# A change to a kernel

A Trainium2 kernel in raw Bass. Each change is traced through the code before it is run; then its result is given, and at the end why.

## The inputs

From the reference program:

~~~python
kernel_name = 'mk_gps_d1_gnn_r8_35c801'
~~~

The reference program's inputs, by name, type and shape:

~~~text
x: float32 [6250, 256]
src: int32 [200000]
dst: int32 [200000]
edge_type_20: int32 [200000]
edge_weight1: float32 [200000, 1]
L0_gnn_weight: float32 [20, 256, 256]
L0_mix_Wqkv: float32 [768, 256]
L0_mix_bqkv: float32 [768]
L0_mix_Wproj: float32 [256, 256]
L0_mix_bproj: float32 [256]
L0_mix_temperature: float32 [1, 8, 1, 1]
L0_ffn_W1: float32 [256, 1024]
L0_ffn_b1: float32 [1024]
L0_ffn_Wg: float32 [1024, 8]
L0_ffn_bg: float32 [8]
L0_ffn_Wd: float32 [8, 1024, 256]
L0_ffn_bd: float32 [8, 256]
~~~

## The kernel

This version passes the check below. Parts that the changes do not touch are left out, as marked.

~~~python
from contextlib import ExitStack
import numpy as np
import concourse.bass as bass
from concourse import mybir
# ... lines 5 to 10 stand in the diff
N, C = 6250, 256
KC = C // P
TILES = (N + P - 1) // P
NPAD = TILES * P
LAST = N - (TILES - 1) * P
LN_EPS = 1e-5
E, RELS = 200000, 20
GE = 4
GROUP = GE * P
WIN = 64
GPT = 4
GROUPS = 2 * GPT * TILES
CHUNKS = (GROUPS + P - 1) // P
COLS = GROUPS * GE
FULL_G, REST_E = E // GROUP, E % GROUP
WINDOWS = (N + WIN - 1) // WIN
AGG = N + WIN
assert GROUPS * GROUP >= E and FULL_G // P == CHUNKS - 1
HEADS, D = 8, 32
DV = D + 1
SHIFTS = D // 2
PAIRS = HEADS * SHIFTS * D
PT = PAIRS // P
# ... lines 34 to 38 left out
HID, EXP = 1024, 8
HC = HID // P
def after(eng, sem, value):
    if isinstance(value, int) and value <= 0:
        return
    eng.wait_ge(sem, value)
class Chain:
    def __init__(self, eng, sem, per=0):
        self.eng, self.sem, self.per, self.n, self.base = eng, sem, per, 0, 0
    def start(self, done):
        self.base, self.n = done * self.per, 0
    def end(self):
        assert self.n == self.per, (self.n, self.per)
    def mark(self, ins):
        self.n += 1
        ins.then_inc(self.sem, 1)
        return self.n
    def wait(self, n=None):
        self.eng.wait_ge(self.sem, self.base + (self.n if n is None else n))
    def __call__(self, ins):
        self.mark(ins)
        self.wait()
def loop(eng, body, first=1, last=TILES):
    body(first)
# ... lines 63 to 68 stand in the diff
    def __enter__(self):
        self.ctx.__enter__()
        return self
    def __exit__(self, *a):
        return self.ctx.__exit__(*a)
    def sb(self, name, shape, dt=F32):
        return self.ctx.enter_context(self.nc.sbuf_tensor(name, shape, dt))
    def ps(self, name, shape):
        return self.ctx.enter_context(self.nc.psum_tensor(name, shape, F32))
    def sem(self, name):
        return self.ctx.enter_context(self.nc.semaphore(name))
    def sems(self, name, n):
# ... lines 81 to 93 stand in the diff
        span = s.sb("e_span", [P, CHUNKS])
        wide = s.sb("e_wide", [P, 1])
        turned = s.ps("e_turned", [P, 2, GE, P])
        rows = s.ps("e_rows", [1, CHUNKS, P])
        count = s.ps("e_count", [1, 1])
        padded, loaded, ident_ready = s.sem("padded"), s.sem("loaded"), s.sem("ident_ready")
        ready, rows_ready, turned_sem, emptied = s.sem("ready"), s.sem("rows_ready"), s.sem("turned"), s.sem("emptied")
        steps = s.sem("dve_steps")
        block = s.block()
        named = {"src": src, "rel": rel, "dst": dst}
        def load(eng, out, a):
            eng.dma_start(out[:, 0:CHUNKS - 1, :],
                          a[0:(CHUNKS - 1) * P * GROUP].rearrange("(c g e) -> g c e", g=P, e=GROUP)).then_inc(loaded, 16)
            tail(eng, out[:, CHUNKS - 1, :], a)
        def tail(eng, out, a):
            g0, g1 = (CHUNKS - 1) * P, FULL_G
            eng.dma_start(out[0:g1 - g0, :], a[g0 * GROUP:g1 * GROUP].rearrange("(g e) -> g e", e=GROUP)).then_inc(loaded, 16)
            eng.dma_start(out[g1 - g0:g1 - g0 + 1, 0:REST_E], a[g1 * GROUP:E].rearrange("(g e) -> g e", g=1)).then_inc(loaded, 16)
        @block.sync
        def _(sp):
            sp.wait_ge(padded, 5)
            for k in ("dst", "src", "rel"):
# ... lines 116 to 121 stand in the diff
                nc.gpsimd.memset(raw[k][:, CHUNKS - 1, :], 0).then_inc(padded, 1)
            nc.gpsimd.memset(raw["dst"][:, CHUNKS - 1, :], N - 1).then_inc(padded, 1)
            nc.gpsimd.memset(top[:], 0).then_inc(padded, 1)
            nc.gpsimd.memset(nrm[:, CHUNKS - 1, :], 0.0).then_inc(padded, 1)
            nc.gpsimd.memset(keep.ident[:], 0.0).then_inc(ident_ready, 1)
            pool.wait_ge(ident_ready, 1)
            nc.gpsimd.affine_select(out=keep.ident[:], in_=keep.ident[:], compare_op=ALU.not_equal, fill=1.0,
                                    base=0, pattern=[[-1, P]], channel_multiplier=1).then_inc(ident_ready, 1)
# ... lines 130 to 136 stand in the diff
            v.wait_ge(loaded, 16 * 14)
            step.mark(nc.vector.tensor_copy(dstf[:], raw["dst"][:]))
            step.mark(nc.vector.tensor_copy(topf[:], top[:]))
            step.mark(nc.vector.tensor_scalar(idx[:], raw["src"][:], float(RELS), None, ALU.mult))
            step.wait()
            step.mark(nc.vector.tensor_tensor(idx[:], idx[:], raw["rel"][:], ALU.add))
            step.mark(nc.vector.tensor_reduce(low[:], dstf[:], AX_X, ALU.min))
            step.mark(nc.vector.tensor_reduce(high[:, 0:CHUNKS - 1], dstf[:, 0:CHUNKS - 1, :], AX_X, ALU.max))
            step.mark(nc.vector.tensor_reduce(high[:, CHUNKS - 1:CHUNKS], topf[:], AX_X, ALU.max))
            step.wait()
            step.mark(nc.vector.tensor_tensor(span[:], high[:], low[:], ALU.subtract))
            for c in range(CHUNKS):
                step.mark(nc.vector.tensor_scalar(dstf[:, c, :], dstf[:, c, :], low[:, c:c + 1], None, ALU.subtract))
            step.wait()
            step(nc.vector.tensor_scalar(span[:], span[:], float(WIN), None, ALU.is_ge))
            nc.vector.tensor_reduce(wide[:], span[:], AX_X, ALU.add).then_inc(ready, 1)
            v.wait_ge(rows_ready, 1)
            nc.vector.tensor_copy(keep.base[:], rows[:].rearrange("o c g -> o (c g)")[:, 0:GROUPS]).then_inc(emptied, 1)
            nc.vector.tensor_copy(keep.far[:], count[:]).then_inc(emptied, 1)
            n = 0
            for out in (keep.winT, keep.idxT, keep.nrmT):
                for c in range(CHUNKS):
                    g = min(P, GROUPS - c * P)
                    v.wait_ge(turned_sem, n + 1)
                    nc.vector.tensor_copy(out[:, c * P * GE:(c * P + g) * GE].rearrange("p (g j) -> p j g", j=GE),
                                          turned[:, n % 2, :, 0:g]).then_inc(emptied, 1)
                    n += 1
# ... lines 164 to 170 stand in the diff
            n = 0
            for a in (dstf, idx, nrm):
                for c in range(CHUNKS):
                    after(pe, emptied, n + 1 if n >= 2 else 0)
                    for j in range(GE):
                        last = nc.tensor.transpose(turned[:, n % 2, j, :], a[:, c, j * P:(j + 1) * P], keep.ident[:])
                    last.then_inc(turned_sem, 1)
# ... lines 178 to 271 stand in the diff
            with eng.Fori(1, TILES // 2) as i:
# ... lines 273 to 329 stand in the diff
        self.nc, self.keep, self.table, self.first = nc, keep, table, first
        self.counted = counted
        k = f"g_{tag}"
        self.rows = s.sb(f"{k}_rows", [P, GPT, GE, C])
        self.where = s.sb(f"{k}_where", [P, GPT, GE], I32)
        self.hot = s.sb(f"{k}_hot", [P, GPT, GE, WIN])
        self.node_regs = [nc.vector.alloc_register(f"{k}_node{j}") for j in range(GPT)]
        self.sum = s.ps(f"{k}_sum", [P, 2, 512])
        self.where_ready, self.pool_go = s.sem("where_ready"), s.sem("pool_go")
        self.equal_ready = s.sem("equal_ready")
        self.gathered = s.sems("gathered", GPT)
        self.hot_ready = s.sem("hot_ready")
        self.summed = s.sem("summed")
        self.added = s.sem("added")
    def cols(self, at, j=0, n=GPT * GE):
        return bass.ds((at - 1) * (GPT * GE) + (self.first + j) * GE, n)
    def pool_fetch(self, pool, i, at=None):
        at = i if at is None else at
        for j in range(GPT):
# ... lines 349 to 354 left out
            for t in range(GE):
                self.nc.gpsimd.indirect_dma_start(
                    self.rows[:, j, t, :], None, self.table,
                    bass.IndirectOffsetOnAxis(ap=self.where[:, j, t:t + 1], axis=0)).then_inc(self.gathered[j], 16)
    def vector_hot(self, v, i, at=None):
# ... lines 360 to 368 left out
        self.nc.vector.tensor_tensor(hot, hot, cols(self.keep.nrmT), ALU.mult).then_inc(self.hot_ready, 1)
        v.load(self.node_regs, self.keep.base[0:1, bass.ds((at - 1) * GPT + self.first, GPT)])
    def tensor_sum(self, pe, i, j):
# ... lines 372 to 379 left out
        last.then_inc(self.summed, 1)
    def vector_add(self, v, i, j):
        v.wait_ge(self.summed, GPT * (i - 1) + (j + 1))
        after(v, self.added, GPT * (i - 1) + j)
        node = v.snap(self.node_regs[j], min_val=0, max_val=N)
        self.nc.vector.tensor_tensor(self.keep.aggT[:, :, bass.ds(node, WIN)], self.keep.aggT[:, :, bass.ds(node, WIN)],
                                     self.sum[:, j % 2, 0:KC * WIN].rearrange("p (k w) -> p k w", w=WIN),
                                     ALU.add).then_inc(self.added, 1)
def heads(a, n):
    return a.rearrange("p (h d) -> p h d", d=n)
HP = HEADS // 2
DV2 = 2 * DV
RES = 2 * D
def pair_features(nc, out, z, hp, ready):
    a = z[:, 2 * hp:2 * hp + 2, :]
    part = a.ap[0]
    shifted = bass.AP(a.tensor, a.offset, [part, (DW, 2), (1, SHIFTS), (1, D)])
    plain = bass.AP(a.tensor, a.offset, [part, (DW, 2), (0, SHIFTS), (1, D)])
    n = 2 * SHIFTS * D
    nc.vector.tensor_tensor(out[:, hp * n:(hp + 1) * n].rearrange("p (h s d) -> p h s d", s=SHIFTS, d=D),
                            plain, shifted, ALU.mult).then_inc(ready, 1)
def rest_features(nc, out, z, ready):
    nc.vector.tensor_tensor(out[:, :, 0:D], z[:, :, 0:D], z[:, :, SHIFTS:DW], ALU.mult).then_inc(ready, 1)
    nc.vector.tensor_copy(out[:, :, D:RES], z[:, :, 0:D]).then_inc(ready, 1)
def root_inverse(nc, step, inv, sd, ss):
    step(nc.vector.reciprocal(inv[:], sd[:]))
# ... lines 406 to 413 stand in the diff
        xT = s.sb("m_xT", [P, KC, P])
        kv = s.sb("m_kv", [P, 2 * C])
        sq = s.sb("m_sq", [P, C])
        ss, sd, inv = (s.sb(f"m_{n}", [P, HEADS]) for n in ("ss", "sd", "inv"))
        kd = s.sb("m_kd", [P, HEADS, DW])
        kk = s.sb("m_kk", [P, PAIRS])
        kr = s.sb("m_kr", [P, HEADS, RES + 1])
        v1 = s.sb("m_v1", [P, HEADS, DV])
        proj = s.ps("m_proj", [P, 512])
        acc = s.ps("m_acc", [P, HP + 1, 512])
        x_ready, projected, kv_ready, squared = s.sem("x_ready"), s.sem("projected"), s.sem("kv_ready"), s.sem("squared")
        ss_ready, sd_ready, feats_ready, v_ready, multiplied = (s.sem(n) for n in (
            "ss_ready", "sd_ready", "feats_ready", "v_ready", "multiplied"))
        pairsT = s.sb("m_pairsT", [P, HP, 512])
        restT = s.sb("m_restT", [P, HP, 2 * RES])
        oneT = s.sb("m_oneT", [P, HP])
        zeroed, steps, kd_ready, emptied, turned = (s.sem(n) for n in ("zeroed", "dve_steps", "kd_ready", "emptied", "turned"))
        block = s.block()
        @block.gpsimd
        def _(pool):
            nc.gpsimd.memset(v1[:], 1.0).then_inc(zeroed, 1)
            nc.gpsimd.memset(kr[:], 1.0).then_inc(zeroed, 1)
            for a in (pairsT, restT, oneT, keep.mom, keep.momw):
                nc.gpsimd.memset(a[:], 0.0).then_inc(zeroed, 1)
            loop(pool, lambda i: g.pool_fetch(pool, i))
        @block.scalar
        def _(act):
            def tile(t):
                act.wait_ge(kv_ready, t)
                nc.scalar.activation(sq[:], kv[:, 0:C], ACT.Square).then_inc(squared, 1)
                act.wait_ge(ss_ready, t)
                nc.scalar.activation(sd[:], ss[:], ACT.Sqrt).then_inc(sd_ready, 1)
# ... lines 446 to 452 left out
        def _(v):
            step = Chain(v, steps, 5)
            def fix(t):
                after(v, projected, t - 1)
                nc.vector.tensor_scalar(xT[:], keep.xnT[:, :, bass.ds((t - 1) * P, P)], 1.0, None,
                                        ALU.mult).then_inc(x_ready, 1)
            def norm(t):
# ... lines 460 to 462 left out
                nc.vector.tensor_tensor(kv[:], proj[:], keep.bias_qkv[:, C:3 * C], ALU.add).then_inc(kv_ready, 1)
                v.wait_ge(squared, t)
                step(nc.vector.tensor_reduce(ss[:], heads(sq[:], D), AX_X, ALU.add))
                nc.vector.tensor_scalar(ss[:], ss[:], ROOT_EPS * ROOT_EPS, None, ALU.max).then_inc(ss_ready, 1)
                v.wait_ge(sd_ready, t)
                root_inverse(nc, step, inv, sd, ss)
                scaled = inv[:].rearrange("p (h o) -> p h o", o=1)
                for a, n in ((0, D), (D, SHIFTS)):
                    last = nc.vector.scalar_tensor_tensor(out=kd[:, :, a:a + n], in0=heads(kv[:, 0:C], D)[:, :, 0:n],
# ... lines 472 to 479 left out
            nc.vector.memset(keep.aggT[:], 0.0).then_inc(zeroed, 1)
# ... lines 481 to 486 left out
            def body(i):
# ... lines 488 to 493 left out
                for hp in range(HP):
                    if not is_last(i):
                        v.wait_ge(multiplied, HP * (i - 1) + (hp + 1))
# ... lines 497 to 499 left out
            v.wait_ge(multiplied, HP * TILES)
            for h2 in range(2):
                rows = slice(64 * h2, 64 * h2 + DV)
                rest = acc[rows, HP, 0:HP * (RES + 1)].rearrange("p (a f) -> p a f", f=RES + 1)
                nc.vector.tensor_copy(pairsT[rows], acc[rows, 0:HP, :]).then_inc(emptied, 1)
                nc.vector.tensor_copy(restT[rows, :, h2 * RES:(h2 + 1) * RES], rest[:, :, 0:RES]).then_inc(emptied, 1)
                nc.vector.tensor_copy(oneT[rows, :], rest[:, :, RES]).then_inc(emptied, 1)
            v.wait_ge(turned, 1)
            for h2 in range(2):
                src = slice(64 * h2, 64 * h2 + DV)
                dst = slice(DV * h2, DV * h2 + DV)
# ... lines 511 to 520 left out
        def _(pe):
            def project(t):
                pe.wait_ge(x_ready, t)
# ... lines 524 to 527 left out
            def multiply(i, hp):
                first = isinstance(i, int) and i == 1
                m = LAST if is_last(i) else P
                pe.wait_ge(feats_ready, 3 * HP * (i - 1) + 3 * (hp + 1))
                pe.wait_ge(v_ready, HP * (i - 1) + (hp + 1))
# ... lines 533 to 543 left out
            def body(i):
                for hp in range(HP):
                    multiply(i, hp)
                    if hp == 0 and not is_last(i):
                        project(i + 1)
                    g.tensor_sum(pe, i, hp)
            loop(pe, body)
            pe.wait_ge(emptied, 6)
# ... lines 552 to 556 left out
            last.then_inc(turned, 1)
FB = 4
# ... lines 559 to 561 left out
def readout(nc, keep, table, x, x1):
    with Scope(nc) as s:
        g = Gather(nc, s, keep, table, GPT * TILES, "queries")
        xT = s.sb("q_xT", [P, KC, P])
        xs = s.sb("q_x", [P, C])
        q = s.sb("q_q", [P, C])
        sq = s.sb("q_sq", [P, C])
        ss, sd, inv, ry = (s.sb(f"q_{n}", [P, HEADS]) for n in ("ss", "sd", "inv", "ry"))
# ... lines 570 to 577 left out
        turned = s.ps("q_turned", [P, 2, FB, P])
# ... lines 579 to 587 left out
        block = s.block()
# ... lines 589 to 591 left out
        def _(sp):
            def body(i):
                after(sp, res_ready, i - 1)
                if is_last(i):
                    sp.dma_start(xs[0:LAST, :], x[(TILES - 1) * P:N, :]).then_inc(x_loaded, 16)
                    sp.wait_ge(res_ready, i)
                    sp.dma_start(x1[(TILES - 1) * P:NPAD, :], res[:]).then_inc(stored, 16)
                else:
                    sp.dma_start(xs[:], x[bass.ds((i - 1) * P, P), :]).then_inc(x_loaded, 16)
                    sp.wait_ge(res_ready, i)
                    sp.dma_start(x1[bass.ds((i - 1) * P, P), :], res[:]).then_inc(stored, 16)
            loop(sp, body)
            sp.wait_ge(stored, TILES * 16)
        @block.gpsimd
        def _(pool):
            loop(pool, lambda i: g.pool_fetch(pool, i))
        @block.scalar
        def _(act):
            def square(t):
                act.wait_ge(q_ready, t)
                nc.scalar.activation(sq[:], q[:], ACT.Square).then_inc(squared, 1)
            def root(t):
                act.wait_ge(ss_ready, t)
                nc.scalar.activation(sd[:], ss[:], ACT.Sqrt).then_inc(sd_ready, 1)
# ... lines 616 to 618 left out
            def copy(i, b):
                act.wait_ge(turned_sem, FCH * (i - 1) + (b + 1))
                after(act, multiplied, FCH * (i - 1) + (b + 1 - RING))
                nc.scalar.copy(fT[:, b % RING], turned[:, b % 2]).then_inc(copied, 1)
            def body(i):
                for b in range(FCH):
                    copy(i, b)
                    if b == 2 and not is_last(i):
                        square(i + 1)
                        root(i + 1)
                    if b == 3 and not is_first(i):
                        copy_output(i - 1)
# ... lines 631 to 635 left out
        def _(v):
            step = Chain(v, steps, 6)
            def fix(t):
                after(v, projected, t - 1)
                nc.vector.tensor_scalar(xT[:], keep.xnT[:, :, bass.ds((t - 1) * P, P)], 1.0, None,
                                        ALU.mult).then_inc(x_ready, 1)
            def norm(t):
# ... lines 643 to 701 left out
        def _(pe):
# ... lines 703 to 708 left out
            def turn(i, b):
# ... lines 710 to 778 left out
def weights(nc, keep, wqkv, bqkv, wproj, bproj, temperature):
    with Scope(nc) as s:
        rows = 3 * C // P
        w = s.sb("w_qkv", [P, rows, C])
        wp = s.sb("w_proj", [P, KC, C])
        turned = s.ps("w_turned", [P, KC, 2, 512])
        loaded, turned_sem, factors = s.sem("loaded"), s.sem("turned"), s.sem("factors")
        block = s.block()
        @block.sync
        def _(sp):
            sp.dma_start(w[:], wqkv.rearrange("(r p) c -> p r c", p=P)).then_inc(loaded, 16)
            sp.dma_start(wp[:], wproj.rearrange("(r p) c -> p r c", p=P)).then_inc(loaded, 16)
            sp.dma_start(keep.bias_qkv[:], bqkv.partition_broadcast(P)).then_inc(loaded, 16)
            sp.dma_start(keep.bias_p[:], bproj.partition_broadcast(P)).then_inc(loaded, 16)
            sp.dma_start(keep.temp[:], temperature.rearrange("a h b c -> (a h b c)").partition_broadcast(P)).then_inc(loaded, 16)
        @block.tensor
        def _(pe):
            pe.wait_ge(loaded, 5 * 16)
            for k in range(KC):
                for r in range(rows):
                    nc.tensor.transpose(turned[:, k, r * P // 512, r * P % 512:r * P % 512 + P],
                                        w[:, r, k * P:(k + 1) * P], keep.ident[:])
                for r in range(KC):
                    last = nc.tensor.transpose(turned[:, k, 1, 256 + r * P:256 + (r + 1) * P],
                                               wp[:, r, k * P:(k + 1) * P], keep.ident[:])
            last.then_inc(turned_sem, 1)
# ... lines 805 to 819 left out
def far_edges(nc, keep, table):
    with Scope(nc) as s:
        g = Gather(nc, s, keep, table, 0, "far", counted=1)
        shifted, shift_seen = s.sem("shifted"), s.sem("shift_seen")
        block = s.block()
        steps = GROUPS // GPT
        def rounds(eng, body, before=None):
# ... lines 827 to 834 left out
        def _(pool):
            pool.sem_inc(g.where_ready, GPT)
            rounds(pool, lambda i, at: g.pool_fetch(pool, i, at))
# ... lines 838 to 848 left out
            def body(i, at):
                g.vector_hot(v, i, at)
                for j in range(GPT):
                    g.vector_add(v, i, j)
            rounds(v, body, shift)
        @block.tensor
        def _(pe):
            pe.sem_inc(g.summed, GPT)
            def body(i, at):
                for j in range(GPT):
                    g.tensor_sum(pe, i, j)
            rounds(pe, body)
def second_norm(nc, keep, x1, rows):
    with Scope(nc) as s:
        agg = s.sb("n_agg", [P, KC, LB * P])
        x1s = s.sb("n_x1", [P, LB, C])
        both = s.sb("n_both", [P, LB, 2, C])
        xc = s.sb("n_xc", [P, LB, C])
        total, var, sd, inv = (s.sb(f"n_{n}", [P, LB]) for n in ("total", "var", "sd", "inv"))
# ... lines 868 to 873 left out
        block = s.block()
# ... lines 875 to 879 left out
        def _(sp):
            def body(i):
                after(sp, x2_ready, i - 1)
                sp.dma_start(x1s[:], x1[batch(i), :].rearrange("(t p) c -> p t c", p=P)).then_inc(x1_loaded, 16)
                sp.wait_ge(xn_ready, i)
                sp.dma_start(rows_flat[batch(i), :].rearrange("(t p) c -> p t c", p=P),
                             both[:].rearrange("p t two c -> p t (two c)")).then_inc(stored, 16)
            loop(sp, body, last=batches)
            sp.wait_ge(stored, 16 * batches)
        @block.scalar
        def _(act):
            def body(i):
                act.wait_ge(xc_ready, i)
                after(act, xn_turned, i - 1)
                nc.scalar.activation(both[:, :, 0, :], xc[:], ACT.Square).then_inc(squared, 1)
                act.wait_ge(var_ready, i)
                nc.scalar.activation(sd[:], var[:], ACT.Sqrt).then_inc(sd_ready, 1)
            loop(act, body, last=batches)
        @block.vector
        def _(v):
            step = Chain(v, steps, 7)
            def wide(a):
                return a[:].rearrange("p (t o) -> p t o", o=1).broadcast_to([P, LB, C])
# ... lines 903 to 956 left out
DEEP, LEAD = 4, 2
assert SLOTS % DEEP == 0
def choose(nc, keep, Wd, W1, b1, Wg, bg, bd, order):
    with Scope(nc) as s:
# ... lines 961 to 970 left out
        first, start = s.sb("c_first", [P, EXP]), s.sb("c_start", [P, EXP])
        valid = s.sb("c_valid", [P, TILES])
        before = s.sb("c_before", [P, P])
# ... lines 974 to 988 left out
        half = LB * P // 2
# ... lines 990 to 993 left out
        block = s.block()
# ... lines 995 to 1042 left out
        def _(act):
            act.wait_ge(b1_turned, 1)
            nc.scalar.copy(keep.b1T[:], b1p[:, 0:HC]).then_inc(keep.b1_ready, 1)
            act.wait_ge(keep.b1_ready, 1)
            def body(i):
                for c in range(HC):
                    for q in range(2):
                        act.wait_ge(h_summed, 2 * HC * (i - 1) + (2 * c + q + 1))
                        if q == 0:
                            after(act, gated, HC * (i - 1) + (c - 1))
                        nc.scalar.activation(h[:, c % 2, q * half:(q + 1) * half], hp[:, c % 2, q, 0:half], ACT.Gelu,
                                             bias=keep.b1T[:, c:c + 1]).then_inc(h_ready, 1)
            loop(act, body, last=batches)
            act.wait_ge(shifted, 1)
            nc.scalar.activation(prob[:], logit[:], ACT.Exp).then_inc(exps, 1)
        @block.vector
        def _(v):
            v.wait_ge(loaded, 64)
            def body(i):
                v.wait_ge(gated, HC * i)
                shape = [P, LB, EXP]
                nc.vector.tensor_tensor(logit[:, bass.ds((i - 1) * LB, LB), :],
                                        lg[:, 0:LB * EXP].rearrange("p (t e) -> p t e", e=EXP),
                                        bgb[:].rearrange("p (o e) -> p o e", o=1).broadcast_to(shape),
                                        ALU.add).then_inc(logit_ready, 1)
# ... lines 1068 to 1103 left out
            total = upto[0:1, k, TILES - 1, :]
# ... lines 1105 to 1125 left out
        def _(pe):
            pe.wait_ge(loaded, 64)
            nc.tensor.transpose(b1p[:, 0:HC], b1r[:], keep.ident[0:HC, 0:HC]).then_inc(b1_turned, 1)
            def gate(i, c):
                pe.wait_ge(h_ready, 2 * HC * (i - 1) + 2 * (c + 1))
# ... lines 1131 to 1154 left out
def experts(nc, keep, rows, order, out):
    with Scope(nc) as s:
        om = s.sb("f_om", [P, DEEP, 2])
        node = s.sb("f_node", [P, DEEP, 1], I32)
        xs = s.sb("f_xs", [P, DEEP, 2 * C])
        xT = s.sb("f_xT", [P, KC, P])
# ... lines 1161 to 1163 left out
        turned = s.ps("f_turned", [P, 512])
        hp = s.ps("f_hp", [P, 2, 4, P])
        y = s.ps("f_y", [P, 2, 512])
        listed, gathered, stored = (s.sems(n, DEEP) for n in ("listed", "gathered", "stored"))
        node_ready, pool_go, turned_sem, xT_ready, h_summed, h_ready, y_ready, z_ready, res_ready = (s.sem(n) for n in (
            "node_ready", "pool_go", "turned", "xT_ready", "h_summed", "h_ready", "y_ready", "z_ready", "res_ready"))
        block = s.block()
# ... lines 1171 to 1183 left out
        def _(sp):
            def body(t, k, i):
                after(sp, res_ready, t - DEEP)
                off = sp.value_load(keep.offs[0:1, bass.ds(t - 1, 1)], min_val=0, max_val=EXP * REGION)
                sp.dma_start(om[:, k, :], order[bass.ds(off, P), :]).then_inc(listed[k], 16)
            slots(sp, body)
        @block.gpsimd
        def _(pool):
            def fetch(t, k, i):
# ... lines 1193 to 1198 left out
                nc.gpsimd.indirect_dma_start(xs[:, k, :], None, rows_flat,
                                             bass.IndirectOffsetOnAxis(ap=node[:, k, :], axis=0)).then_inc(gathered[k], 16)
            def body(t, k, i):
                if not (isinstance(t, int) and t > SLOTS - LEAD):
                    fetch(*ahead(t, k, i, LEAD))
                pool.wait_ge(res_ready, t)
                pool.sem_inc(pool_go, 1)
                nc.gpsimd.indirect_dma_start(out, bass.IndirectOffsetOnAxis(ap=node[:, k, :], axis=0), res[:, k, :], None,
                                             bounds_check=N - 1, oob_is_err=False).then_inc(stored[k], 16)
# ... lines 1208 to 1210 left out
            for k in range(DEEP):
                pool.wait_ge(stored[k], 16 * (SLOTS // DEEP))
        @block.scalar
        def _(act):
            def body(t, k, i):
                for b in range(2):
                    act.wait_ge(h_summed, 2 * (t - 1) + (b + 1))
                    if b == 0:
                        after(act, y_ready, t - 1)
                    for c in range(per):
                        n = b * per + c
                        nc.scalar.activation(h[:, n, :], hp[:, b, c, :], ACT.Gelu,
                                             bias=keep.b1T[:, n:n + 1]).then_inc(h_ready, 1)
            act.wait_ge(keep.b1_ready, 1)
            slots(act, body)
        @block.vector
        def _(v):
            def copy(t, k, i):
                v.wait_ge(turned_sem, t)
                after(v, h_summed, 2 * (t - 1))
                nc.vector.tensor_copy(xT[:].rearrange("p k n -> p (k n)"), turned[:, 0:C]).then_inc(xT_ready, 1)
            def body(t, k, i):
# ... lines 1233 to 1237 left out
                nc.vector.tensor_tensor(z[:], y[:, k % 2, 0:C], keep.bd[:, bass.ds(e * C, C)], ALU.add).then_inc(z_ready, 1)
# ... lines 1239 to 1241 left out
                nc.vector.scalar_tensor_tensor(out=res[:, k, :], in0=z[:], scalar=om[:, k, 1:2], in1=xs[:, k, C:2 * C],
                                               op0=ALU.mult, op1=ALU.add).then_inc(res_ready, 1)
            v.wait_ge(keep.wd_loaded, 16 * (HC + 1))
# ... lines 1245 to 1247 left out
        def _(pe):
            def turn(t, k, i):
                pe.wait_ge(gathered[k], 16 * i)
                after(pe, xT_ready, t - 1)
                for c in range(KC):
                    last = nc.tensor.transpose(turned[:, c * P:(c + 1) * P], xs[:, k, c * P:(c + 1) * P], keep.ident[:])
                last.then_inc(turned_sem, 1)
            def body(t, k, i):
# ... lines 1256 to 1268 left out
                for c in range(HC):
                    pe.wait_ge(h_ready, HC * (t - 1) + (c + 1))
                    last = nc.tensor.matmul(y[:, k % 2, 0:C], h[:, c, :], keep.wd[:, c, bass.ds(e * C, C)],
                                            start=(c == 0), stop=(c == HC - 1))
                last.then_inc(y_ready, 1)
            pe.wait_ge(keep.wd_loaded, 16 * (HC + 1))
            turn(1, 0, 1)
            slots(pe, body)
class Keep:
    pass
def build(nc, x, src, dst, edge_type_20, edge_weight1, L0_gnn_weight, L0_mix_Wqkv, L0_mix_bqkv, L0_mix_Wproj,
          L0_mix_bproj, L0_mix_temperature, L0_ffn_W1, L0_ffn_b1, L0_ffn_Wg, L0_ffn_bg, L0_ffn_Wd, L0_ffn_bd, out):
    table = nc.dram_tensor("table", (NPAD * RELS, C), F32, kind="Internal").ap()
    x1 = nc.dram_tensor("x1", (NPAD, C), F32, kind="Internal").ap()
    rows = nc.dram_tensor("rows", (NPAD, 2, C), F32, kind="Internal").ap()
    order = nc.dram_tensor("order", ((EXP + 1) * REGION, 2), F32, kind="Internal").ap()
    keep = Keep()
    with Scope(nc) as s:
# ... lines 1287 to 1323 stand in the diff
        experts(nc, keep, rows, order, out)
_INS = ['x', 'src', 'dst', 'edge_type_20', 'edge_weight1', 'L0_gnn_weight', 'L0_mix_Wqkv', 'L0_mix_bqkv',
        'L0_mix_Wproj', 'L0_mix_bproj', 'L0_mix_temperature', 'L0_ffn_W1', 'L0_ffn_b1', 'L0_ffn_Wg', 'L0_ffn_bg',
        'L0_ffn_Wd', 'L0_ffn_bd']
_OUTS = [((N, C), 'float32')]
def kernel(**inputs):
    import numpy as _np
    import concourse.bacc as _bacc
    from concourse import mybir as _mybir
    from concourse.bass_utils import run_bass_kernel_spmd as _run
    nc = _bacc.Bacc("TRN2", target_bir_lowering=False, num_devices=1)
    arrays, args = {}, []
# ... lines 1336 to 1346 left out
~~~

## The check

Each version is built for the chip and then run in the instruction-level simulator with its race detector on. The run must end, and the outputs must be finite and agree with the reference within bounds. A version can fail by a data race, a semaphore race, a deadlock, NaN or inf, wrong values, a read of memory that it has not written, or a refusal by the build. The simulator fills memory that was never written with NaN and refuses most reads of bytes that still belong to an earlier tile.

## Change 1, to the kernel above

~~~diff
--- before.py
+++ after.py
@@ -5,6 +5,7 @@
 ALU = mybir.AluOpType
 ACT = mybir.ActivationFunctionType
 F32 = mybir.dt.float32
+F32R = mybir.dt.float32r
 I32 = mybir.dt.int32
 AX_X = mybir.AxisListType.X
 P = 128
@@ -63,6 +64,8 @@
     with eng.Fori(first + 1, last) as i:
         body(i)
     body(last)
+def is_last(i):
+    return isinstance(i, int) and i == TILES
 class Scope:
     def __init__(self, nc):
         self.nc, self.ctx = nc, ExitStack()
@@ -81,13 +84,15 @@
         return [self.sem(f"{name}{i}") for i in range(n)]
     def block(self):
         return self.ctx.enter_context(self.nc.Block())
-def edges(nc, keep, src, dst, rel, norm):
+def edges(nc, keep, src, dst, rel, norm, weight):
     with Scope(nc) as s:
-        raw = {k: s.sb(f"e_{k}", [P, CHUNKS, GROUP], I32) for k in ("src", "rel", "dst")}
+        def room(n):
+            size = CHUNKS * GROUP
+            return keep.xnT[:].rearrange("p k n -> p (k n)")[:, n * size:(n + 1) * size]\
+                .rearrange("p (c e) -> p c e", e=GROUP)
+        raw = {k: room(n).bitcast(I32) for n, k in enumerate(("src", "rel", "dst"))}
         top = s.sb("e_top", [P, GROUP], I32)
-        nrm = s.sb("e_nrm", [P, CHUNKS, GROUP])
-        idx = s.sb("e_idx", [P, CHUNKS, GROUP])
-        dstf = s.sb("e_dstf", [P, CHUNKS, GROUP])
+        nrm, idx, dstf = room(3), room(4), room(5)
         topf = s.sb("e_topf", [P, GROUP])
         low = s.sb("e_low", [P, CHUNKS])
         high = s.sb("e_high", [P, CHUNKS])
@@ -116,6 +121,9 @@
                 load(sp, raw[k], named[k])
             tail(sp, top, dst)
             load(sp, nrm, norm)
+            for k in range(KC):
+                sp.dma_start(keep.weight[:, k],
+                             weight[:, k * P:(k + 1) * P, :].rearrange("r p o -> p r o")).then_inc(keep.w_loaded, 16)
         @block.gpsimd
         def _(pool):
             for k in ("src", "rel"):
@@ -130,7 +138,6 @@
             nc.gpsimd.iota(keep.offsets[:], [[1, WIN]], base=0, channel_multiplier=0,
                            allow_small_or_imprecise_dtypes=True).then_inc(ident_ready, 1)
             nc.gpsimd.memset(keep.ones[:], 1.0).then_inc(ident_ready, 1)
-            nc.gpsimd.memset(keep.eps[:], LN_EPS).then_inc(ident_ready, 1)
         @block.vector
         def _(v):
             step = Chain(v, steps)
@@ -164,7 +171,7 @@
         @block.tensor
         def _(pe):
             pe.wait_ge(ready, 1)
-            pe.wait_ge(ident_ready, 5)
+            pe.wait_ge(ident_ready, 4)
             for c in range(CHUNKS):
                 nc.tensor.matmul(rows[:, c, :], low[:, c:c + 1], keep.ident[:], start=True, stop=True)
             nc.tensor.matmul(count[:], wide[:], keep.ones[:, 0:1], start=True, stop=True).then_inc(rows_ready, 1)
@@ -178,94 +185,28 @@
                     n += 1
 LB = 7
 assert TILES % LB == 0
-def norm_x(nc, keep, x):
-    with Scope(nc) as s:
-        xs = s.sb("l_x", [P, LB, C])
-        sq = s.sb("l_sq", [P, LB, C])
-        total, var, sd, inv, root = (s.sb(f"l_{n}", [P, LB]) for n in ("total", "var", "sd", "inv", "root"))
-        turned = s.ps("l_turned", [P, LB, KC, P])
-        padded, loaded = s.sem("padded"), s.sem("loaded")
-        var_ready, sd_ready, xn_ready = s.sem("var_ready"), s.sem("sd_ready"), s.sem("xn_ready")
-        turned_sem, emptied, steps = s.sem("turned"), s.sem("emptied"), s.sem("dve_steps")
-        root_ready = s.sem("root_ready")
-        block = s.block()
-        steps_per = 8
-        @block.sync
-        def _(sp):
-            def body(i):
-                after(sp, turned_sem, i - 1)
-                if isinstance(i, int) and i == TILES // LB:
-                    first = (i - 1) * LB * P
-                    sp.dma_start(xs[:, 0:LB - 1, :], x[first:first + (LB - 1) * P, :]
-                                 .rearrange("(t p) c -> p t c", p=P)).then_inc(loaded, 16)
-                    sp.dma_start(xs[0:LAST, LB - 1, :], x[first + (LB - 1) * P:N, :]).then_inc(loaded, 16)
-                else:
-                    sp.dma_start(xs[:], x[bass.ds((i - 1) * (LB * P), LB * P), :]
-                                 .rearrange("(t p) c -> p t c", p=P)).then_inc(loaded, 16)
-            sp.wait_ge(padded, 1)
-            loop(sp, body, last=TILES // LB)
-        @block.scalar
-        def _(act):
-            def body(i):
-                act.wait_ge(var_ready, i)
-                nc.scalar.activation(sd[:], var[:], ACT.Sqrt).then_inc(sd_ready, 1)
-            loop(act, body, last=TILES // LB)
-        @block.vector
-        def _(v):
-            step = Chain(v, steps, steps_per)
-            def wide(a):
-                return a[:].rearrange("p (t o) -> p t o", o=1).broadcast_to([P, LB, C])
-            def body(i):
-                step.start(i - 1)
-                v.wait_ge(loaded, i * 16 if not (isinstance(i, int) and i == TILES // LB) else (i + 1) * 16)
-                step(nc.vector.tensor_reduce(total[:], xs[:], AX_X, ALU.add))
-                step(nc.vector.tensor_scalar(total[:], total[:], 1.0 / C, None, ALU.mult))
-                step(nc.vector.tensor_tensor(xs[:], xs[:], wide(total), ALU.subtract))
-                step(nc.vector.tensor_tensor(sq[:], xs[:], xs[:], ALU.mult))
-                step(nc.vector.tensor_reduce(var[:], sq[:], AX_X, ALU.add))
-                nc.vector.tensor_scalar(var[:], var[:], 1.0 / C, LN_EPS, ALU.mult, ALU.add).then_inc(var_ready, 1)
-                v.wait_ge(sd_ready, i)
-                step(nc.vector.reciprocal(inv[:], sd[:]))
-                v.wait_ge(var_ready, i)
-                step(nc.vector.tensor_tensor(inv[:], inv[:], var[:], ALU.mult))
-                nc.vector.tensor_tensor(root[:], inv[:], sd[:], ALU.add).then_inc(root_ready, 1)
-                v.wait_ge(root_ready, i)
-                step(nc.vector.reciprocal(root[:], root[:]))
-                nc.vector.scalar_tensor_tensor(out=xs[:], in0=xs[:], scalar=2.0, in1=wide(root), op0=ALU.mult,
-                                               op1=ALU.mult).then_inc(xn_ready, 1)
-                step.end()
-                v.wait_ge(turned_sem, i)
-                for k in range(KC):
-                    nc.vector.tensor_scalar(keep.xnT[:, k, bass.ds((i - 1) * (LB * P), LB * P)]
-                                            .rearrange("p (t n) -> p t n", n=P),
-                                            turned[:, :, k, :], 1.0, None, ALU.mult).then_inc(emptied, 1)
-            nc.vector.memset(xs[:], 0.0).then_inc(padded, 1)
-            loop(v, body, last=TILES // LB)
-        @block.tensor
-        def _(pe):
-            def body(i):
-                pe.wait_ge(xn_ready, i)
-                after(pe, emptied, KC * (i - 1))
-                for t in range(LB):
-                    for k in range(KC):
-                        last = nc.tensor.transpose(turned[:, t, k, :], xs[:, t, k * P:(k + 1) * P], keep.ident[:])
-                last.then_inc(turned_sem, 1)
-            loop(pe, body, last=TILES // LB)
 CH = 10
 RPC = RELS // CH
 BANKS = 5
-def relations(nc, keep, weight, table):
+def relations(nc, keep, x, table):
     with Scope(nc) as s:
-        w = s.sb("r_w", [P, KC, RELS, C])
-        xT = s.sb("r_xT", [P, 2, KC, P])
+        xs = s.sb("r_x", [P, 2, C])
+        sq = s.sb("r_sq", [P, C])
+        total, var, sd, inv = (s.sb(f"r_{n}", [P, 1]) for n in ("total", "var", "sd", "inv"))
+        xT = s.sb("r_xT", [P, 2, 2, KC, P], F32R)
+        w_high, w_low = (s.sb(f"r_w_{n}", [P, KC, RELS, C], F32R) for n in ("high", "low"))
         rows = keep.aggT[:].rearrange("p k n -> p (k n)")[:, 0:2 * RELS * C].rearrange("p (b c) -> p b c", b=2)
         acc = s.ps("r_acc", [P, BANKS, 512])
-        w_loaded, stored = s.sem("w_loaded"), s.sems("stored", 2)
-        x_ready = s.sem("x_ready")
-        summed, emptied = s.sem("summed"), s.sems("emptied", 2)
-        half = CH // 2
+        turned = s.ps("r_turned", [P, 512])
+        loaded, stored, emptied = s.sems("x_loaded", 2), s.sems("stored", 2), s.sems("emptied", 2)
+        (high_ready, w_ready, xc_ready, squared, var_ready, sd_ready, xn_ready, turned_sem, xT_high, xT_low, xn_kept,
+         summed, steps) = (s.sem(n) for n in (
+             "w_high_ready", "w_ready", "xc_ready", "squared", "var_ready", "sd_ready", "xn_ready", "turned",
+             "xT_high", "xT_low", "xn_kept", "summed", "dve_steps"))
         block = s.block()
         out = table.rearrange("(n r) c -> n (r c)", r=RELS)
+        half = CH // 2
+        step = Chain(nc.vector, steps, 7)
         def pairs(eng, body):
             body(1, 0, 1)
             body(2, 1, 1)
@@ -273,57 +214,133 @@
                 for k in range(2):
                     body(2 * i + (k + 1), k, i + 1)
             body(TILES, 0, TILES // 2 + 1)
-        def evacuate(eng, copy, mine):
+        def piece(a, c):
+            return a[:, :, c * RPC:(c + 1) * RPC, :]
+        def empty(eng, copy, n, k, i, c):
+            eng.wait_ge(summed, CH * (n - 1) + (c + 1))
+            if c < 2:
+                after(eng, stored[k], (i - 1) * 16)
+            copy(rows[:, k, c * 512:(c + 1) * 512], acc[:, c % BANKS, :]).then_inc(emptied[c % 2], 1)
+        @block.gpsimd
+        def _(pool):
             def body(n, k, i):
-                for c in mine:
-                    eng.wait_ge(summed, CH * (n - 1) + (c + 1))
-                    if c == mine[0]:
-                        after(eng, stored[k], (i - 1) * 16)
-                    copy(rows[:, k, c * 512:(c + 1) * 512], acc[:, c % BANKS, :]).then_inc(emptied[c % 2], 1)
-            return body
+                after(pool, turned_sem, n - 2)
+                if is_last(n):
+                    pool.dma_start(xs[0:LAST, k, :], x[(n - 1) * P:N, :]).then_inc(loaded[k], 16)
+                else:
+                    pool.dma_start(xs[:, k, :], x[bass.ds((n - 1) * P, P), :]).then_inc(loaded[k], 16)
+            pairs(pool, body)
         @block.sync
         def _(sp):
-            for k in range(KC):
-                sp.dma_start(w[:, k], weight[:, k * P:(k + 1) * P, :].rearrange("r p o -> p r o")).then_inc(w_loaded, 16)
             def body(n, k, i):
                 sp.wait_ge(emptied[0], half * n)
                 sp.wait_ge(emptied[1], half * n)
-                first = (n - 1) * P
-                dst = out[first:first + P, :] if isinstance(n, int) else out[bass.ds(first, P), :]
-                sp.dma_start(dst, rows[:, k, :]).then_inc(stored[k], 16)
+                sp.dma_start(out[bass.ds((n - 1) * P, P), :], rows[:, k, :]).then_inc(stored[k], 16)
             pairs(sp, body)
             sp.wait_ge(stored[0], (TILES // 2 + 1) * 16)
             sp.wait_ge(stored[1], (TILES // 2) * 16)
         @block.scalar
         def _(act):
-            pairs(act, evacuate(act, nc.scalar.copy, list(range(0, CH, 2))))
+            def square(n, k):
+                act.wait_ge(xc_ready, n)
+                nc.scalar.activation(sq[:], xs[:, k, :], ACT.Square).then_inc(squared, 1)
+            def root(n):
+                act.wait_ge(var_ready, n)
+                nc.scalar.activation(sd[:], var[:], ACT.Sqrt).then_inc(sd_ready, 1)
+            def split(n, k):
+                act.wait_ge(turned_sem, n)
+                after(act, summed, CH * (n - 2))
+                nc.scalar.copy(xT[:, k, 0].rearrange("p c n -> p (c n)"), turned[:, 0:C]).then_inc(xT_high, 1)
+            act.wait_ge(keep.w_loaded, 16 * KC)
+            square(1, 0)
+            root(1)
+            for c in range(CH):
+                nc.scalar.copy(piece(w_high, c), piece(keep.weight, c)).then_inc(high_ready, 1)
+            split(1, 0)
+            def body(n, k, i):
+                for c in range(0, CH, 2):
+                    empty(act, nc.scalar.copy, n, k, i, c)
+                    if is_last(n):
+                        continue
+                    if c == 2:
+                        square(n + 1, 1 - k)
+                    if c == 4:
+                        root(n + 1)
+                    if c == 6:
+                        split(n + 1, 1 - k)
+            pairs(act, body)
         @block.vector
         def _(v):
-            empty = evacuate(v, nc.vector.tensor_copy, list(range(1, CH, 2)))
-            def fix(n, k):
-                after(v, summed, CH * (n - 2))
-                nc.vector.tensor_scalar(xT[:, k], keep.xnT[:, :, bass.ds((n - 1) * P, P)], 1.0, None,
-                                        ALU.mult).then_inc(x_ready, 1)
+            def centre(n, k, i):
+                v.wait_ge(loaded[k], 16 * i)
+                step.start(n - 1)
+                step(nc.vector.tensor_reduce(total[:], xs[:, k, :], AX_X, ALU.add))
+                step(nc.vector.tensor_scalar(total[:], total[:], 1.0 / C, None, ALU.mult))
+                nc.vector.tensor_scalar(xs[:, k, :], xs[:, k, :], total[:], None, ALU.subtract).then_inc(xc_ready, 1)
+            def normalise(n, k):
+                v.wait_ge(squared, n)
+                step(nc.vector.tensor_reduce(var[:], sq[:], AX_X, ALU.add))
+                nc.vector.tensor_scalar(var[:], var[:], 1.0 / C, LN_EPS, ALU.mult, ALU.add).then_inc(var_ready, 1)
+                v.wait_ge(sd_ready, n)
+                root_inverse(nc, step, inv, sd, var)
+                step.end()
+                nc.vector.tensor_scalar(xs[:, k, :], xs[:, k, :], inv[:], 2.0, ALU.mult, ALU.mult).then_inc(xn_ready, 1)
+            def split(n, k):
+                v.wait_ge(turned_sem, n)
+                nc.vector.tensor_scalar(keep.xnT[:, :, bass.ds((n - 1) * P, P)],
+                                        turned[:, 0:C].rearrange("p (k n) -> p k n", k=KC), 1.0, None,
+                                        ALU.mult).then_inc(xn_kept, 1)
+                v.wait_ge(xT_high, n)
+                nc.vector.tensor_tensor(xT[:, k, 1], turned[:, 0:C].rearrange("p (k n) -> p k n", k=KC),
+                                        xT[:, k, 0].bitcast(F32), ALU.subtract).then_inc(xT_low, 1)
+            centre(1, 0, 1)
+            normalise(1, 0)
+            v.wait_ge(keep.w_loaded, 16 * KC)
+            for c in range(CH):
+                v.wait_ge(high_ready, c + 1)
+                nc.vector.tensor_tensor(piece(w_low, c), piece(keep.weight, c), piece(w_high, c).bitcast(F32),
+                                        ALU.subtract).then_inc(w_ready, 1)
+            split(1, 0)
             def body(n, k, i):
-                if not (isinstance(n, int) and n == TILES):
-                    fix(n + 1, 1 - k)
-                empty(n, k, i)
-            fix(1, 0)
+                for c in range(1, CH, 2):
+                    empty(v, nc.vector.tensor_copy, n, k, i, c)
+                    if is_last(n):
+                        continue
+                    if c == 1:
+                        centre(n + 1, 1 - k, i + k)
+                    if c == 3:
+                        normalise(n + 1, 1 - k)
+                    if c == 7:
+                        split(n + 1, 1 - k)
             pairs(v, body)
         @block.tensor
         def _(pe):
-            pe.wait_ge(w_loaded, 16 * KC)
+            def turn(n, k):
+                pe.wait_ge(xn_ready, n)
+                after(pe, xn_kept, n - 1)
+                after(pe, xT_high, n - 1)
+                after(pe, xT_low, n - 1)
+                for c in range(KC):
+                    last = nc.tensor.transpose(turned[:, c * P:(c + 1) * P], xs[:, k, c * P:(c + 1) * P], keep.ident[:])
+                last.then_inc(turned_sem, 1)
             def body(n, k, i):
+                pe.wait_ge(xT_high, n)
+                pe.wait_ge(xT_low, n)
                 for c in range(CH):
-                    if c == 0:
-                        pe.wait_ge(x_ready, n)
+                    if isinstance(n, int) and n == 1:
+                        pe.wait_ge(w_ready, c + 1)
                     old = (c - BANKS) % CH
                     after(pe, emptied[old % 2], half * (n - 2 if c < BANKS else n - 1) + (old // 2 + 1))
-                    for kc in range(KC):
-                        last = nc.tensor.matmul(acc[:, c % BANKS, :], xT[:, k, kc, :],
+                    products = [(a, w, kc) for a, w in ((0, w_high), (0, w_low), (1, w_high))
+                                for kc in range(KC)]
+                    for m, (a, w, kc) in enumerate(products):
+                        last = nc.tensor.matmul(acc[:, c % BANKS, :], xT[:, k, a, kc, :],
                                                 w[:, kc, c * RPC:(c + 1) * RPC, :].rearrange("p r o -> p (r o)"),
-                                                start=(kc == 0), stop=(kc == KC - 1))
+                                                start=(m == 0), stop=(m == len(products) - 1))
                     last.then_inc(summed, 1)
+                    if c == 6 and not is_last(n):
+                        turn(n + 1, 1 - k)
+            turn(1, 0)
             pairs(pe, body)
 class Gather:
     def __init__(self, nc, s, keep, table, first, tag, counted=0):
@@ -406,8 +423,6 @@
     step(nc.vector.tensor_tensor(inv[:], inv[:], ss[:], ALU.mult))
     step(nc.vector.tensor_tensor(inv[:], inv[:], sd[:], ALU.add))
     step(nc.vector.reciprocal(inv[:], inv[:]))
-def is_last(i):
-    return isinstance(i, int) and i == TILES
 def moments(nc, keep, table):
     with Scope(nc) as s:
         g = Gather(nc, s, keep, table, 0, "keys")
@@ -1287,37 +1302,37 @@
         keep.ident = s.sb("k_ident", [P, P])
         keep.offsets = s.sb("k_offsets", [P, WIN])
         keep.ones = s.sb("k_ones", [P, P])
-        keep.eps = s.sb("k_eps", [P, 1])
         keep.idxT = s.sb("k_idxT", [P, COLS], I32)
         keep.winT = s.sb("k_winT", [P, COLS])
         keep.nrmT = s.sb("k_nrmT", [P, COLS])
         keep.base = s.sb("k_base", [1, GROUPS], I32)
         keep.far = s.sb("k_far", [1, 1], I32)
-        keep.wT = s.sb("k_wT", [P, KC, 3 * C])
-        keep.wpT = s.sb("k_wpT", [P, KC, C])
-        keep.bias_qkv = s.sb("k_bias_qkv", [P, 3 * C])
-        keep.bias_p = s.sb("k_bias_p", [P, C])
-        keep.temp = s.sb("k_temp", [P, HEADS])
-        keep.factor = s.sb("k_factor", [P, 3])
-        keep.mom = s.sb("k_mom", [P, PT, DV2])
-        keep.momw = s.sb("k_momw", [P, HP, DV2])
-        keep.mom1 = s.sb("k_mom1", [1, HEADS * DV])
-        edges(nc, keep, src, dst, edge_type_20, edge_weight1.rearrange("e o -> (e o)"))
-        weights(nc, keep, L0_mix_Wqkv, L0_mix_bqkv, L0_mix_Wproj, L0_mix_bproj, L0_mix_temperature)
-        keep.w1 = s.sb("k_w1", [P, KC, HID])
-        keep.b1T = s.sb("k_b1T", [P, HC])
         keep.which = s.sb("k_which", [1, SLOTS], I32)
         keep.offs = s.sb("k_offs", [1, SLOTS], I32)
-        keep.wd_loaded, keep.b1_ready = s.sem("wd_loaded"), s.sem("b1_ready")
+        keep.w_loaded, keep.wd_loaded, keep.b1_ready = s.sem("w_loaded"), s.sem("wd_loaded"), s.sem("b1_ready")
         keep.xnT = s.sb("k_xnT", [P, KC, NPAD])
         with Scope(nc) as t:
             keep.aggT = t.sb("k_aggT", [P, KC, AGG])
-            norm_x(nc, keep, x)
-            relations(nc, keep, L0_gnn_weight, table)
+            keep.weight = keep.aggT[:].rearrange("p k n -> p (k n)")[:, 0:KC * RELS * C]\
+                .rearrange("p (k r c) -> p k r c", k=KC, c=C)
+            edges(nc, keep, src, dst, edge_type_20, edge_weight1.rearrange("e o -> (e o)"), L0_gnn_weight)
+            relations(nc, keep, x, table)
+            keep.wT = t.sb("k_wT", [P, KC, 3 * C])
+            keep.wpT = t.sb("k_wpT", [P, KC, C])
+            keep.bias_qkv = t.sb("k_bias_qkv", [P, 3 * C])
+            keep.bias_p = t.sb("k_bias_p", [P, C])
+            keep.temp = t.sb("k_temp", [P, HEADS])
+            keep.factor = t.sb("k_factor", [P, 3])
+            keep.mom = t.sb("k_mom", [P, PT, DV2])
+            keep.momw = t.sb("k_momw", [P, HP, DV2])
+            keep.mom1 = t.sb("k_mom1", [1, HEADS * DV])
+            weights(nc, keep, L0_mix_Wqkv, L0_mix_bqkv, L0_mix_Wproj, L0_mix_bproj, L0_mix_temperature)
             moments(nc, keep, table)
             readout(nc, keep, table, x, x1)
             far_edges(nc, keep, table)
             second_norm(nc, keep, x1, rows)
+        keep.w1 = s.sb("k_w1", [P, KC, HID])
+        keep.b1T = s.sb("k_b1T", [P, HC])
         keep.wd = s.sb("k_wd", [P, HC, EXP * C])
         keep.bd = s.sb("k_bd", [P, EXP * C])
         choose(nc, keep, L0_ffn_Wd, L0_ffn_W1, L0_ffn_b1, L0_ffn_Wg, L0_ffn_bg, L0_ffn_bd, order)
~~~

### Trace

**1. The diff, hunk by hunk.**
- Header: adds `F32R` and moves `is_last` up.
- `edges`: takes `weight`. `raw`, `nrm`, `idx` and `dstf` become six rooms of `keep.xnT`. Sync also loads `keep.weight` on `w_loaded`. The `eps` memset goes, and PE waits `ident_ready` 4.
- `norm_x` is removed.
- `relations`: normalises x itself and splits x and W into F32R high and low parts. It has new `xs`, `sq`, `xT`, `w_high`, `w_low`, the PSUM bank `turned`, and new semaphores.
- `build`: `keep.weight` is placed in `aggT`; several keeps move into scope `t`; `w1` and `b1T` are allocated later.

**2. Rooms in `xnT`.** TILES = 49 and NPAD = 6272, so `xnT` holds 12544 words per partition. GROUPS = 392, CHUNKS = 4, size = 2048. Six rooms end at 12288, inside and disjoint. The `loaded` count is 3·3 + 2 + 3 = 14, as awaited; the weight copies count on another semaphore. `relations` writes `xnT` only in a later block, after these consumers have been waited for.

**3. `ident_ready`.** The increments are ident memset 1, affine_select 2, iota 3, ones 4. Waiting for 4 covers all. No printed line reads `keep.eps`.

**4. Does evacuation overwrite weights that are still needed?** `keep.weight` covers flat words 0..10239 of `aggT`, and `rows` covers the same words. Piece c occupies c·512..c·512+511 and 5120 + the same.
- Tile 1 (k=0) chunk c writes c·512..+511 after `summed` c+1. PE's chunk c waited for `w_ready` c+1. DVE raised that after reading piece c, having waited `high_ready` c+1 from ACT's read. Later pieces are untouched.
- Tile 2 writes the upper half, after all ten pieces have been read.
- ACT and DVE both wait `w_loaded` 32, the sum of both loads. This closes.

**5. The loops.** `pairs` gives n = 1, 2, then i = 1..23 gives 3..48, then 49. `centre(n + 1, 1 - k, i + k)`: n=1 gives (2,1,1), n=2 gives (3,0,2), n=48 with argument 24 gives (49,0,25), so `loaded[0]` ≥ 400, the 25th load. Each refill waits `turned_sem` n−2, so a slot has one load in flight. Stores total 25 and 24, matching the final waits.

**6. Normalising.** Chain marks are 2 in `centre`, 1 for the variance and 4 in `root_inverse`: 7, as `step.end()` asserts. The mean is complete before it is used as a scalar. ACT squares after `xc_ready`; DVE rewrites `xs` after `squared`. `sq` is rewritten only after `root(n-1)` saw `var_ready`, which follows the reduction. `var` and `sd` are ordered by `sd_ready` and the steps. With v as variance, 2/(sd + v/sd) is 1/sqrt(v).

**7. Last tile.** LAST = 106. Rows 106..127 of `xs[:, 0]` retain tile 47's normalised values. They are written and finite. Each transposed column belongs to one row, so real nodes are not mixed with them.

**8. Slots of `xT` and bank `turned`.** ACT writes high(n) after `summed` 10(n−2); DVE writes low after `xT_high`. PE waits both before tile n. `turn(n)` waits `xn_kept`, `xT_high` and `xT_low` at n−1, so no transpose overwrites a value being read.

**9. Do the engines block each other?** For middle n: PE c=0 needs chunk 5 of n−1; c=4 needs chunk 9 of n−1; c=5 needs chunk 0 of n; c=6 needs chunk 1. DVE empties 1, centres n+1, empties 3 and waits `squared`, which ACT gives after chunk 2. DVE then waits `sd_ready`, which ACT gives after chunk 4. PE reaches chunk 4 without either. `turn(n+1)` after chunk 6 then has `xn_ready`. ACT's split follows chunk 6, DVE's follows chunk 7, and PE's c=7..9 need chunks 2..4, all obtainable. At the start, DVE's `normalise(1)` needs only ACT's `square(1)` and `root(1)`, which precede the weight copies. No cycle.

**10. PSUM capacity and banks.** `acc` takes 5 banks and `turned` one: 6 of 8. Chunk c+5 reuses chunk c's bank after it was emptied. `turned` has two readers, though: ACT's `nc.scalar.copy(xT[:, k, 0]...)` and DVE's `xn_kept` copy both wait `turned_sem`, and neither waits for the other. The Trainium skill (PSUM) says ScalarE and VectorE reads of one bank and quadrant at once do collide. Can they meet in time? In steady state ACT may go at `turned_sem`, while DVE first needs chunk 7's sum, six 512-column matmuls later, and then its evacuation. In tile 1 ACT copies after its tenth piece, while DVE still subtracts that 1024-element piece. ACT's copy is 256 elements, so overlap is unlikely, but no semaphore orders the pair. As reads, they cannot alter each other's bytes; a detector that treats the bank as one unordered resource would object. This stays open as a risk.

**11. Operands.** Stationary and moving are both F32R, written as F32R by ACT copies or DVE subtracts. The residues use F32 bitcasts. Three products per half, 6 matmuls, start at m=0 and stop at m=5; output is 512 fp32 columns in one bank. Dropping low·low loses only a second-order term. The transposes keep F32 on both sides. GpSimd touches no PSUM.

**12. SBUF in bytes during `relations`.** ident, offsets, ones 1280; three column tables 18816; base 1568; far 4; `xnT` 50176; `aggT` 50512; `xs` 2048; `sq` 1024; four scalars 16; `xT` 4096; the two weights 81920. Sum: 211460. The Trainium skill (SBUF) gives about 208 KiB, leaving about 1,400. `which` and `offs` depend on SLOTS, whose line is left out. Tiles of 128 over 8 experts need at most 56 slots, 448 bytes. That gives 211908, and rounding small tensors to 32 bytes adds about 156. It fits narrowly.

**13. Lifetimes.** `wT`, `wpT`, biases, `temp`, `factor` and moments are allocated before `weights`, `moments` and `readout`. `w1` and `b1T` come before `choose`, which receives W1 and b1 and writes `b1T`. `moments` clears `aggT` after all stores were awaited.

**14. Weighing.** Ordering, counts and aliases close. The riskiest new access is evacuation over `keep.weight`, closed by `pe.wait_ge(w_ready, c + 1)`. The remaining doubts are the shared read of `turned` and the narrow SBUF margin. The forecast is a pass.

Verdict before the run: it passes the check (chance of passing: 71 in 100).

### Result

The version failed with a data race.

~~~text
PsumBankConflict: PSUM bank conflict (core 0): DVE READ(r_turned) and the earlier Activation READ(r_turned) both use PSUM bank 5, partitions 0-31, and nothing orders them: the earlier instruction is Activation instruction #13 and engine DVE is only synchronized with Activation instructions through #12.
Prior Instruction I-315 : ACT TensorCopy wait:S[turned]>=1 out=[dt.float32r@r_xT_set:[[1024, 128], [1, 256]]] in=[dt.float32@r_turned_set:[[512, 128], [1, 256]]]  update:S[xT_high]++1
Current Instruction I-481 : DVE TensorScalarPtr wait:S[turned]>=1 out=[dt.float32@k_xnT_set:[[12544, 128], [6272, 2], [1, 128]]] in=[dt.float32@r_turned_set:[[512, 128], [1, 256]], 1] op0=AluOpType.mult reverse0=False op1=AluOpType.bypass reverse1=False apply_transpose=False is_tensor_scalar_addr=False is_scalar_tensor_tensor=False is_tensor_tensor_scan=False negate_second_output=False  update:S[xn_kept]++1
~~~

## Trying a fix

Step 10 named this pair. ACT I-315, `split`'s copy, is instruction #13 after two activations and ten weight copies; `high_ready` orders DVE only through #12. DVE I-481, the `xn_kept` copy, needs `xT_high` before it too, because both read bank 5 after `turned` >= 1.

~~~diff
--- before.py
+++ after.py
@@ -288,8 +288,8 @@
             def split(n, k):
                 v.wait_ge(turned_sem, n)
+                v.wait_ge(xT_high, n)
                 nc.vector.tensor_scalar(keep.xnT[:, :, bass.ds((n - 1) * P, P)],
                                         turned[:, 0:C].rearrange("p (k n) -> p k n", k=KC), 1.0, None,
                                         ALU.mult).then_inc(xn_kept, 1)
-                v.wait_ge(xT_high, n)
                 nc.vector.tensor_tensor(xT[:, k, 1], turned[:, 0:C].rearrange("p (k n) -> p k n", k=KC),
                                         xT[:, k, 0].bitcast(F32), ALU.subtract).then_inc(xT_low, 1)
~~~

ACT's copy now completes before either DVE read of `turned`. `turn(n + 1)` still waits for `xn_kept`, `xT_high` and `xT_low`, so the bank is not rewritten early. ACT's split needs nothing from DVE's split of the same tile, so no cycle appears; counts and space stay unchanged. The `acc` banks pass between engines through `emptied` and `summed`. A fault in a later phase, hidden by this early stop, is the main remaining risk. Chance of passing: 86 in 100.

The patched version passed the check.

The run confirms the cause: with `v.wait_ge(xT_high, n)` ahead of both DVE reads of `turned`, the check passes, though the patched version was not run on a chip. This is a real ordering, so it cures the fault. It gives up only the freedom of the `xn_kept` copy to run beside ACT's copy; the rest of the change stays.

## Why change 1 failed

The deciding rule is the one in the check's message, and the Trainium skill (PSUM) agrees: two engines on one bank and quadrant at once collide, reads against reads included. Before the change, `norm_x` had a single reader of its `turned`, DVE, so no such pair existed.

A chip is exposed too: by that page, overlapping reads raise `PSUM_COLLISION` and mostly return wrong data. Whether these two overlap there was not run.

The trace in hindsight. Step 10 reached the exact pair and cited the collision rule, then kept it only as a risk: "As reads, they cannot alter each other's bytes". The page it cites says that colliding reads mostly return wrong data, so the sentence does not make the pair harmless. It also leaned on timing, "overlap is unlikely", though the same sentence goes on "no semaphore orders the pair", and the check fails on accesses that nothing orders.

Counting ACT's instructions up to its `turned` copy against DVE's last wait on ACT would have shown the gap in tile 1. Step 14's "Ordering, counts and aliases close" therefore contradicts step 10. Step 8 holds but covers only PE against the readers, not the readers against each other.

Step 12 recounts correctly, and so do the store totals in step 5. The trace named the SBUF margin as a second doubt; both versions got past the build, so it was no fault.

To carry over. When a change gives a PSUM bank a second reader on another engine, look for waits that order the two readers, directly or through another engine, wherever they share a quadrant of the bank. A shared wait on the producer does not order them, and read against read still counts as a bank collision.
